# A change to a kernel

A Trainium2 kernel in raw Bass. Each change is traced through the code before it is run; then its result is given, and at the end why.

## The inputs

From the reference program:

~~~python
kernel_name = 'mk_adj_resnorm_d2_adj_r2_43e054'
_drawn_inputs = setup_inputs
def setup_inputs(seed: int=0):
    np.random.seed(seed)
    _w = jnp.asarray
    def _rec_inputs():
        import jax
        import jax.numpy as jnp
        _gk = jax.random.key(seed)
        x = -9.806e-05 + 1 * jax.random.normal(jax.random.fold_in(_gk, 1), (4096, 64), jnp.float32)
        _w = (1.0 + jnp.arange(4096, dtype=jnp.float32)) ** (-0.5)
        _w = _w / _w.mean()
        _pij = jnp.clip(0.00195312 * _w[:, None] * _w[None, :], 0.0, 1.0)
        _a = jax.random.uniform(jax.random.fold_in(_gk, 2), (4096, 4096)) < _pij
        adj = _a.astype(jnp.int32)
        return (x, adj)
    x, adj = _rec_inputs()
    def _L0_gnn_setup():
        import jax, jax.numpy as jnp
        import numpy as np
        ALPHA = 0.2
        NEG_BIG = -9000000000000000.0
        key = jax.random.key(seed)
        k1, k2, k3, k4, k5 = jax.random.split(key, 5)
        N, M, F_in, F_out = (4096, 4096, 64, 64)
        item_embs = jax.random.normal(k1, (N, F_in), dtype=jnp.float32)
        entity_embs = jax.random.normal(k2, (M, F_in), dtype=jnp.float32)
        adj = jax.random.randint(k3, (N, M), 0, 2, dtype=jnp.int32)
        W = jax.random.normal(k4, (F_in, F_out), dtype=jnp.float32)
        a = jax.random.normal(k5, (2 * F_out, 1), dtype=jnp.float32)
        return {'item_embs': item_embs, 'entity_embs': entity_embs, 'adj': adj, 'W': W, 'a': a}
    _L0_gnn_all = _L0_gnn_setup()
    _L0_gnn_in = {k: v for k, v in _L0_gnn_all.items() if k in ('entity_embs', 'W', 'a')}
    del _L0_gnn_all
    def _L1_gnn_setup():
        import jax, jax.numpy as jnp
        import numpy as np
        N = 4096
        F_IN = 64
        F_OUT = 64
        ALPHA = 0.2
        NEG_INF = -9000000000000000.0
        key = jax.random.key(seed)
        k1, k2, k3, k4 = jax.random.split(key, 4)
        h = jax.random.normal(k1, (N, F_IN), dtype=jnp.float32)
        adj = jax.random.randint(k2, (N, N), 0, 2, dtype=jnp.int32)
        W = jax.random.normal(k3, (F_OUT, F_IN), dtype=jnp.float32) * (1.0 / np.sqrt(F_IN))
        a = jax.random.normal(k4, (2 * F_OUT,), dtype=jnp.float32) * (1.0 / np.sqrt(2 * F_OUT))
        return {'h': h, 'adj': adj, 'W': W, 'a': a}
    _L1_gnn_all = _L1_gnn_setup()
    _L1_gnn_in = {k: v for k, v in _L1_gnn_all.items() if k in ('W', 'a')}
    del _L1_gnn_all
    return {'x': x, 'adj': adj, 'L0_gnn_entity_embs': _L0_gnn_in['entity_embs'], 'L0_gnn_W': _L0_gnn_in['W'], 'L0_gnn_a': _L0_gnn_in['a'], 'L1_gnn_W': _L1_gnn_in['W'], 'L1_gnn_a': _L1_gnn_in['a']}
def setup_inputs(seed=0):
    import zlib
    import numpy as np
    out = dict(_drawn_inputs(seed))
    spreads = {}
    factors = {}
    for name, (base, spread) in spreads.items():
        noise = np.random.default_rng([zlib.crc32(name.encode()), seed]).standard_normal(out[name].shape)
        drawn = base * np.exp(spread * noise) if base else spread * noise
        out[name] = jnp.asarray(drawn.astype(out[name].dtype))
    for name, factor in factors.items():
        out[name] = (out[name] * factor).astype(out[name].dtype)
    return out
~~~

## The kernel

This version passes the check below. Parts that the changes do not touch are left out, as marked.

~~~python
from contextlib import ExitStack
import concourse.bass as bass
from concourse import mybir
ALU = mybir.AluOpType
ACT = mybir.ActivationFunctionType
AX = mybir.AxisListType
F32 = mybir.dt.float32
BF16 = mybir.dt.bfloat16
I32 = mybir.dt.int32
U8 = mybir.dt.uint8
P = 128
SLOPE = 0.2
EPS = 1e-5
SHRINK = 2.0 ** -40
BIG = 2.0 ** 60
def two_attention_layers(nc, adj, eT, xT, w0T, a0, w1, w1T, a1, out):
    F, N = xT.shape
    T = N // P
    GT = 8
    G = T // GT
    GW = GT * P
    C = -(-N // 3)
    CHUNKS = [(c, min(c + C, N)) for c in range(0, N, C)]
    BANK = 512
# ... lines 25 to 30 stand in the diff
            return ctx.enter_context(nc.sbuf_tensor(name, shape, dt))
        def sem(name):
            return ctx.enter_context(nc.semaphore(name))
        absent = sb("absent", [P, 2 * GT, N], BF16)
        edges = sb("edges", [P, 3, C], I32)
        d_row = sb("d_row", [P, N], F32)
        s_row = sb("s_row", [P, 2, GW], F32)
        probs = sb("probs", [P, 2, GW], F32)
        nodes = sb("nodes", [P, T, VW], F32)
        entities = sb("entities", [P, T, VW], F32)
# ... lines 41 to 67 stand in the diff
        w0T_sb, w1_sb, w1T_sb = tmp_b[0:F, 0, :], tmp_b[0:F, 1, :], tmp_b[0:F, 3, :]
        a_sb = tmp_b[0:F, 2, 0:4].rearrange("f (l c) -> f l c", l=2)
        a_rep = tmp_a[0:F, 0:4, :].rearrange("f (l h) c -> f l (h c)", l=2)
        sum_rep = tmp_a[0:VW, 0:2, :].rearrange("f a b -> f (a b)")
# ... lines 72 to 78 stand in the diff
        misc = ctx.enter_context(nc.psum_tensor("misc", [P, 2, BANK], F32))
        eT_sb = absent[0:F, GT:GT + 2, :].rearrange("p a b -> p (a b)").bitcast(F32)
        xT_sb = absent[0:F, GT + 2:GT + 4, :].rearrange("p a b -> p (a b)").bitcast(F32)
        spare = probs[:, 0, :].bitcast(U8).rearrange("p (s c) -> p s c", s=2)
        weights_in = sem("weights_in")
# ... lines 84 to 86 left out
        chunk_masked = sem("chunk_masked")
        consts_made = sem("consts_made")
        ones_made = sem("ones_made")
# ... lines 90 to 96 left out
        node_kept = sem("node_kept")
        sum_col_done = sem("sum_col_done")
        sum_rep_made = sem("sum_rep_made")
        sum_done = sem("sum_done")
        sum_kept = sem("sum_kept")
        cols_made = sem("cols_made")
# ... lines 103 to 114 stand in the diff
        used = sem("used")
        acc_kept = sem("acc_kept")
        acc_turned = sem("acc_turned")
        attended_made = sem("attended_made")
        den_made = sem("den_made")
# ... lines 120 to 123 left out
        tiles_kept = sem("tiles_kept")
# ... lines 125 to 132 left out
        normed = sem("normed")
        stored = sem("stored")
        block = ctx.enter_context(nc.Block())
        def tiles_place(i):
            return (acc, misc)[i // 2 % 2][:, i % 2, 0:4 * VW].rearrange("p (t f) -> p t f", t=4)
        def turned_place(c):
            return misc[0:F, 0 if c < 6 else c - 6, :]
        def turned_sb(c):
            if c < 6:
                return d_row[0:F, c * BANK:(c + 1) * BANK]
            return s_row[0:F, 1, (c - 6) * BANK:(c - 5) * BANK]
        def node1_places(c):
            if c < 6:
                return misc[:, 1, :], misc[:, 0, 0:8]
            return work[0][:, (c - 6) * BANK:(c - 5) * BANK], acc[:, c - 6, 0:8]
# ... lines 148 to 150 left out
        def _(sp):
            for to, frm in ((w0T_sb, w0T), (a_sb[:, 0, :], a0), (w1_sb, w1), (a_sb[:, 1, :], a1),
                            (w1T_sb, w1T)):
                sp.dma_start(to, frm).then_inc(weights_in, 16)
            sp.dma_start(eT_sb, eT).then_inc(eT_in, 16)
            def load_tile(layer, t, first):
                for c, (a, b) in enumerate(CHUNKS):
                    if not first:
                        sp.wait_ge(chunk_masked, 3 * T * layer + 3 * t + c - 2)
                    sp.dma_start(edges[:, c, 0:b - a], adj[bass.ds(t * P, P), a:b]
# ... lines 161 to 163 left out
            with sp.Fori(1, T) as t:
                load_tile(0, t, False)
            with sp.Fori(0, T) as t:
                load_tile(1, t, False)
            for g in range(G):
                sp.wait_ge(normed, G + g + 1)
# ... lines 170 to 173 left out
        def _(pool):
            steps = [0]
            def mine(ins):
                steps[0] += 1
                ins.then_inc(pool_step, 1)
                pool.wait_ge(pool_step, steps[0])
# ... lines 180 to 186 stand in the diff
                if layer == 0:
# ... lines 188 to 194 stand in the diff
            def diagonal(layer, g):
                n = layer * G + g
                if n >= 2:
                    pool.wait_ge(scored, T * (n - 1))
# ... lines 199 to 206 stand in the diff
                width = F // 2
                while width > 1:
                    mine(pool.tensor_tensor(tmp_a[:, :, 0:width], rows[:, :, 0:width],
                                            rows[:, :, width:2 * width], ALU.add))
                    rows, width = tmp_a, width // 2
                mine(pool.tensor_tensor(stats[:, stat, :], rows[:, :, 0], rows[:, :, 1], ALU.add))
            def finish(layer, g):
                n = layer * G + g
                here = nodes[:, g * GT:(g + 1) * GT, 0:F]
                to = results[layer][:, g * GT:(g + 1) * GT, 0:F]
                pool.wait_ge(attended_made, n + 1)
                pool.wait_ge(sum_kept, layer + 1)
                mine(pool.tensor_tensor(
                    tmp_a[:, :, :], value_sum[:, 0:F].unsqueeze(1).to_broadcast([P, GT, F]),
                    wide(empty[:, n % 2, :]), ALU.mult))
                mine(pool.tensor_tensor(tmp_b[:, :, :], attended[:, :, 0:F], tmp_a[:, :, :], ALU.add))
                pool.wait_ge(den_made, 2 * (n + 1))
                mine(pool.tensor_tensor(tmp_a[:, :, :], tmp_b[:, :, :], wide(dens[:, 1, :]), ALU.mult))
                h, other = tmp_a, tmp_b
                if layer == 0:
                    mine(pool.tensor_tensor(tmp_b[:, :, :], tmp_a[:, :, :], here, ALU.add))
                    h, other = tmp_b, tmp_a
                pool.tensor_scalar(other[:, :, :], h[:, :, :], 0.0, None, ALU.min).then_inc(neg_made, 1)
                mine(pool.tensor_scalar(h[:, :, :], h[:, :, :], 0.0, -1.0, ALU.max, ALU.add))
                pool.wait_ge(neg_exped, n + 1)
                mine(pool.tensor_tensor(h[:, :, :], h[:, :, :], other[:, :, :], ALU.add))
                mine(pool.tensor_tensor(to, here, h[:, :, :], ALU.add))
                row_sums(to, 0)
                mine(pool.tensor_scalar(stats[:, 1, :], stats[:, 0, :], 1.0 / F, None, ALU.mult))
                mine(pool.tensor_tensor(to, to, wide(stats[:, 1, :]), ALU.subtract))
                mine(pool.tensor_tensor(tmp_b[:, :, :], to, to, ALU.mult))
                row_sums(tmp_b, 2)
# ... lines 239 to 252 stand in the diff
        @block.scalar
        def _(act):
            def mask_chunk(layer, t, k, c):
                a, b = CHUNKS[c]
                act.wait_ge(chunk_in[c], 16 * T * layer + 16 * (t + 1))
                nc.scalar.activation(absent[:, k, a:b], edges[:, c, 0:b - a],
# ... lines 259 to 265 stand in the diff
                               .rearrange("p a f -> p (a f)"))
                nc.scalar.activation(probs[:, slot, :], work[slot][:, :], ACT.Exp,
                                     bias=d_col[:, layer, bass.ds(jt, 1)]).then_inc(exped, 1)
            def keep_node1(c):
                tiles = slice(4 * c, 4 * c + 4)
                act.wait_ge(node_done, 8 + c + 1)
                d_all, got = node1_places(c)
                got = got.rearrange("p (t c) -> p t c", t=4)
                ins = nc.scalar.mul(d_row[:, c * BANK:(c + 1) * BANK], d_all, -SHRINK)
                if c >= 6:
# ... lines 276 to 299 stand in the diff
            def keep_acc(n):
                act.wait_ge(used, T * (n + 1))
                if n > 0:
                    act.wait_ge(normed, n)
                for b in range(2):
                    nc.scalar.copy(acc_sb[:, b * BANK:(b + 1) * BANK],
                                   acc[0:VW, b, :]).then_inc(acc_kept, 1)
            def keep_attended(n):
                act.wait_ge(acc_turned, n + 1)
                nc.scalar.copy(attended[:, :, :].rearrange("p (a k) f -> p a (k f)", a=2),
                               misc[:, :, 0:4 * VW]).then_inc(attended_made, 1)
# ... lines 311 to 315 left out
            def group(layer, g):
# ... lines 317 to 320 left out
                if incoming and nxt >= 2:
                    act.wait_ge(filled, T * (nxt - 1))
                def six(q, after):
                    for i in range(SIX):
                        exp_step(layer, g, q * SIX + i, i % 2, n > 0 or "start" not in after or i > 1)
# ... lines 326 to 335 left out
                if n == G - 1:
                    after = {at + 2: c for c, at in enumerate(TURN_AT)}
                    for q in range(1, LEAD // SIX):
# ... lines 339 to 341 left out
                    for jt in range(LEAD, T):
                        exp_step(layer, g, jt, jt % 2, True)
                        if jt in after:
                            keep_node1(after[jt])
                    return
                later = {}
                if g > 0:
                    later[3] = (lambda: exp_neg(layer, g - 1),)
                if g + 1 < G:
                    later[5] = (lambda: keep_spread(n + 1),)
# ... lines 352 to 370 stand in the diff
            mask_tile(0)
            with act.Fori(1, 3) as k:
                mask_tile(k)
            for k in range(3, 7):
                mask_tile(k)
# ... lines 376 to 386 stand in the diff
                keep_attended(layer * G + G - 1)
                exp_neg(layer, G - 1)
                if layer == 0:
                    keep_node1(6)
                    keep_node1(7)
                    keep_last_cols()
# ... lines 393 to 403 stand in the diff
                                  ALU.mult).then_inc(reps_made, 1)
            dve.wait_ge(consts_made, 1)
            for i in range(2):
                dve.tensor_copy(w_wide[:, i, 0:F], ident[0:F, 0:F])
            dve.wait_ge(weights_done, 1)
            for layer in range(2):
                dve.tensor_copy(w_rep[layer], misc[0:F, 0, layer * P:(layer + 1) * P])
            dve.tensor_copy(w_cols[:, 0:1], misc[0:F, 0, P:P + 1])
            dve.tensor_copy(w_cols[:, 1:2], misc[0:F, 0, 2 * P + 1:2 * P + 2])
            dve.tensor_copy(w_wide[:, 0, F:VW], misc[0:F, 0, 0:1])
            dve.tensor_copy(w_wide[:, 1, F:VW],
                            misc[0:F, 0, 2 * P:2 * P + 1]).then_inc(weights_kept, 1)
            dve.tensor_copy(turner[0:F, 0:F], w1T_sb).then_inc(row_turner_made, 1)
            dve.memset(turner[0:F, F:VW], 0.0).then_inc(row_turner_made, 1)
            dve.memset(turner[F:VW, 0:F], 0.0).then_inc(row_turner_made, 1)
# ... lines 419 to 476 stand in the diff
                dve.wait_ge(attended_made, n + 1)
                dve.scalar_tensor_tensor(out=dens[:, 0, :], in0=empty[:, n % 2, :], scalar=float(N),
                                         in1=attended[:, :, F], op0=ALU.mult,
                                         op1=ALU.add).then_inc(den_made, 1)
                dve.wait_ge(den_made, 2 * n + 1)
                dve.reciprocal(dens[:, 1, :], dens[:, 0, :]).then_inc(den_made, 1)
            def row_sums(layer, g, second):
                n = layer * G + g
                if not second:
                    dve.wait_ge(y_made, layer + 1)
                    dve.tensor_reduce(stats[:, 0, :], results[layer][:, g * GT:(g + 1) * GT, 0:F], AX.X,
                                      ALU.add).then_inc(mean_made, 1)
                else:
                    dve.wait_ge(square_made, layer + 1)
                    dve.tensor_reduce(stats[:, 2, :], tmp_a[:, :, :], AX.X,
# ... lines 492 to 495 left out
            def spread_sum(layer):
                dve.wait_ge(sum_col_done, layer + 1)
                dve.tensor_scalar(sum_rep, ones[0:VW, :], acc[0:VW, 0, 0:1], None,
                                  ALU.mult).then_inc(sum_rep_made, 1)
            finish_steps = [0]
            def mine(ins):
                finish_steps[0] += 1
                ins.then_inc(finish_step, 1)
                dve.wait_ge(finish_step, finish_steps[0])
            def wide(column, width=F):
                return column.unsqueeze(2).to_broadcast([P, GT, width])
            def finish_last(layer):
                n = layer * G + G - 1
                here = nodes[:, (G - 1) * GT:T, 0:F]
                to = results[layer][:, (G - 1) * GT:T, 0:F]
                all_alike = s_row[:, (n + 1) % 2, 0:GT * F].rearrange("p (k f) -> p k f", k=GT)
                mine(dve.tensor_tensor(
                    all_alike, value_sum[:, 0:F].unsqueeze(1).to_broadcast([P, GT, F]),
                    wide(empty[:, n % 2, :]), ALU.mult))
                denominator(layer, G - 1)
                mine(dve.tensor_tensor(tmp_b[:, :, :], attended[:, :, 0:F], all_alike, ALU.add))
                dve.wait_ge(den_made, 2 * (n + 1))
                mine(dve.tensor_tensor(tmp_a[:, :, :], tmp_b[:, :, :], wide(dens[:, 1, :]), ALU.mult))
                h, other = tmp_a, tmp_b
                if layer == 0:
                    mine(dve.tensor_tensor(tmp_b[:, :, :], tmp_a[:, :, :], here, ALU.add))
                    h, other = tmp_b, tmp_a
                dve.tensor_scalar(other[:, :, :], h[:, :, :], 0.0, None, ALU.min).then_inc(neg_made, 1)
                mine(dve.scalar_tensor_tensor(out=h[:, :, :], in0=h[:, :, :], scalar=0.0, in1=here,
                                              op0=ALU.max, op1=ALU.add))
                dve.wait_ge(neg_exped, n + 1)
                dve.scalar_tensor_tensor(out=to, in0=other[:, :, :], scalar=-1.0, in1=h[:, :, :],
# ... lines 528 to 530 left out
                mine(dve.tensor_scalar(stats[:, 1, :], stats[:, 0, :], 1.0 / F, None, ALU.mult))
                mine(dve.tensor_tensor(to, to, wide(stats[:, 1, :]), ALU.subtract))
                dve.tensor_tensor(tmp_a[:, :, :], to, to, ALU.mult).then_inc(square_made, 1)
                row_sums(layer, G - 1, True)
                dve.wait_ge(var_made, layer + 1)
                dve.tensor_scalar(stats[:, 3, :], stats[:, 2, :], 1.0 / F, EPS, ALU.mult,
                                  ALU.add).then_inc(spread_var_made, 1)
                dve.wait_ge(last_scale_made, layer + 1)
                dve.tensor_tensor(to, to, wide(stats[:, 1, :]), ALU.mult).then_inc(normed, 1)
            CUTS = [0, C, 5 * BANK, 6 * BANK, N]
            for layer in range(2):
                if layer == 0:
                    for c in range(N // BANK):
                        dve.wait_ge(node_done, c + 1)
                        dve.tensor_scalar(d_row[:, c * BANK:(c + 1) * BANK],
                                          work[c // 2 % 2][:, c % 2 * BANK:(c % 2 + 1) * BANK],
                                          -SHRINK, None, ALU.mult).then_inc(node_kept, 1)
                    dve.wait_ge(node_kept, 8)
                    for k in range(GT):
                        for c, (a, b) in enumerate(CHUNKS):
# ... lines 551 to 557 stand in the diff
                for g in range(G):
                    n = layer * G + g
                    dve.wait_ge(spread_kept, n + 1)
                    for jt in range(T):
# ... lines 562 to 573 stand in the diff
                                keep_turned(TURN_AT.index(jt))
                            if jt == T - 13:
                                dve.wait_ge(node_kept, 8 + 3)
                            if jt == T - 5:
                                dve.wait_ge(node_kept, 8 + 5)
                            if T - 13 <= jt:
                                piece, k = divmod(jt - (T - 13), GT)
                                lowest_of_piece(G, k, piece, CUTS[piece], CUTS[piece + 1])
                if layer == 0:
                    dve.wait_ge(node_kept, 8 + 6)
                    for k in range(5, GT):
                        lowest_of_piece(G, k, 1, CUTS[1], CUTS[2])
                finish_last(layer)
                if layer == 0:
                    keep_turned(6)
                    keep_turned(7)
                    for k in range(GT):
                        lowest_of_piece(G, k, 2, CUTS[2], CUTS[3], True)
                    dve.wait_ge(node_kept, 8 + 8)
                    for k in range(GT):
# ... lines 594 to 604 stand in the diff
                pe.matmul(misc[0:F, 0, layer * P:(layer + 1) * P], w, a_rep[:, layer, :],
                          start=True, stop=True)
            for layer, w in ((0, w0T_sb), (1, w1_sb)):
                last = pe.matmul(misc[0:F, 0, 2 * P + layer:2 * P + layer + 1], w,
                                 a_sb[:, layer, 0:1], start=True, stop=True)
            last.then_inc(weights_done, 1)
            pe.wait_ge(weights_kept, 1)
            pe.wait_ge(eT_in, 16)
            def entity_rows():
                for c in range(N // BANK):
                    if c >= 4:
                        pe.wait_ge(node_kept, c - 3)
                    pe.matmul(work[c // 2 % 2][:, c % 2 * BANK:(c % 2 + 1) * BANK], w_rep[0],
                              eT_sb[:, c * BANK:(c + 1) * BANK],
                              start=True, stop=True).then_inc(node_done, 1)
            def tiles():
                for i in range(16):
                    if i == 8:
                        pe.wait_ge(xT_in, 16)
                    if i >= 4:
                        pe.wait_ge(tiles_kept, i - 3)
                    for t in range(4):
                        at = (i % 8 * 4 + t) * P
                        last = pe.matmul(tiles_place(i)[:, t, :],
                                         (eT_sb, xT_sb)[i // 8][:, at:at + P],
                                         w_wide[:, i // 8, :], start=True, stop=True)
                    last.then_inc(tiles_done, 1)
            def turn_nodes(c):
                pe.wait_ge(normed, c // 2 + 1)
                if c == 0:
                    pe.wait_ge(consts_made, 1)
                if 0 < c < 7:
                    pe.wait_ge(node_kept, 8 + c)
                pe.wait_ge(attended_made, G - 1 if c < 6 else G)
                pe.wait_ge(lowest_made, G)
                for i in range(4):
                    last = pe.transpose(turned_place(c)[:, i * P:(i + 1) * P],
                                        nodes[:, 4 * c + i, 0:F], ident[:, :])
                last.then_inc(turned_done, 1)
            def node1(c):
                pe.wait_ge(turned_kept, c + 1)
                d_all, got = node1_places(c)
                last = pe.matmul(d_all, w_rep[1], turned_sb(c),
                                 start=True, stop=True)
                if c < 6:
                    last = node1_cols(c)
                last.then_inc(node_done, 1)
            def node1_cols(c):
                got = node1_places(c)[1]
                for i in range(4):
                    last = pe.matmul(got[:, 2 * i:2 * i + 2], turned_sb(c)[:, i * P:(i + 1) * P],
                                     w_cols[:, :], start=True, stop=True)
                return last
            def sum_values(layer):
                if layer == 0:
# ... lines 660 to 666 stand in the diff
                last.then_inc(sum_col_done, 1)
            def spread_values(layer):
                pe.wait_ge(sum_rep_made, layer + 1)
                pe.wait_ge(row_turner_made, 4)
                pe.matmul(acc[:, 1, 0:VW], sum_rep,
                          ident[0:VW, 0:VW] if layer == 0 else turner[:, :],
                          start=True, stop=True).then_inc(sum_done, 1)
            def spread(n):
# ... lines 675 to 677 left out
                if n == G:
                    pe.wait_ge(node_kept, 8 + 9)
                for b in range(2):
                    last = pe.matmul(misc[:, b, :], ones[:, :],
# ... lines 682 to 719 stand in the diff
                for b in range(2):
                    if first and n > 0:
                        pe.wait_ge(acc_kept, 2 * n - 1 + b)
                    last = pe.matmul(acc[0:VW, b, :], values_now[:, slot, :],
                                     probs[:, slot, b * BANK:(b + 1) * BANK],
                                     start=first, stop=False, skip_group_check=True)
# ... lines 726 to 731 stand in the diff
                    if n < G:
                        last = pe.transpose(to, mine, ident[0:VW, 0:VW])
                    else:
                        last = pe.matmul(to, mine, turner[:, :], start=True, stop=True)
                last.then_inc(acc_turned, 1)
            def steps(n, a, b):
# ... lines 738 to 744 stand in the diff
                if layer == 0:
                    sum_values(layer)
                    spread_values(layer)
                    spread(0)
                else:
# ... lines 750 to 780 stand in the diff
                        if at in tasks:
# ... lines 782 to 789 stand in the diff
                        turn_nodes(c)
                    for c in (6, 7):
                        node1(c)
                    node1_cols(6)
                    node1_cols(7).then_inc(node_done, 1)
def kernel(x, adj, L0_gnn_entity_embs, L0_gnn_W, L0_gnn_a, L1_gnn_W, L1_gnn_a):
# ... lines 796 to 802 left out
    given = {
        "adj": _np.asarray(adj),
        "eT": e.T, "xT": x.T,
        "w0T": w0.T, "a0": _np.asarray(L0_gnn_a).reshape(2, -1).T,
        "w1": w1, "w1T": w1.T, "a1": _np.asarray(L1_gnn_a).reshape(2, -1).T,
# ... lines 808 to 817 left out
~~~

## The check

Each version is built for the chip and then run in the instruction-level simulator with its race detector on. The run must end, and the outputs must be finite and agree with the reference within bounds. A version can fail by a data race, a semaphore race, a deadlock, NaN or inf, wrong values, a read of memory that it has not written, or a refusal by the build. The simulator fills memory that was never written with NaN and refuses most reads of bytes that still belong to an earlier tile.

## Change 1, to the kernel above

~~~diff
--- before.py
+++ after.py
@@ -25,6 +25,8 @@
     VW = F + 1
     SIX = 6
     LEAD = 3 * GT
+    SEARCH = 27
+    PIECE = -(-N * GT // SEARCH)
     TURN_AT = (6, 10, 14, 18, 22, 26)
     with ExitStack() as ctx:
         def sb(name, shape, dt):
@@ -41,27 +43,25 @@
         values = [entities, nodes]
         results = [nodes, entities]
         values_now = sb("values_now", [P, 2, VW], F32)
-        unused = sb("unused", [P, C + C // 8], U8)
-        u_rows = sb("u_rows", [P, GW], BF16)
+        unused = sb("unused", [P, C], U8)
+        u_row = sb("u_row", [P, GW], F32)
         attended = sb("attended", [P, GT, VW], F32)
         tmp = sb("tmp", [P, 2, GT, F], F32)
         tmp_a, tmp_b = tmp[:, 0, :, :], tmp[:, 1, :, :]
-        acc_sb = tmp[0:VW, :, :, :].rearrange("p a k f -> p (a k f)")
+        tmp_flat = tmp[:, :, :, :].rearrange("p a k f -> p (a k f)")
+        acc_sb = tmp_flat[0:VW, :]
         ident = sb("ident", [P, P], F32)
-        ident_b = sb("ident_b", [P, P], BF16)
         minus_big = sb("minus_big", [P, P], BF16)
         ones = sb("ones", [P, P], F32)
-        pick = sb("pick", [P, P], BF16)
         value_sum = sb("value_sum", [P, VW], F32)
         d_col = sb("d_col", [P, 2, T], F32)
         nd8_col = sb("nd8_col", [P, 2, T], F32)
-        s_col = sb("s_col", [P, 2, T], F32)
-        s8_col = sb("s8_col", [P, 2, T], F32)
-        low = sb("low", [P, 4, GT], F32)
+        s_col = sb("s_col", [P, T], F32)
+        s8_col = sb("s8_col", [P, T], F32)
+        low = sb("low", [P, GT, 5], F32)
         lowest = sb("lowest", [P, GT], F32)
         empty = sb("empty", [P, 2, GT], F32)
-        guards = sb("guards", [P, 4, GT], F32)
-        u_parts = sb("u_parts", [P, GT, 3], BF16)
+        guards = sb("guards", [P, 3, GT], F32)
         dens = sb("dens", [P, 2, GT], F32)
         stats = sb("stats", [P, 4, GT], F32)
         half_neg = sb("half_neg", [P, GT], F32)
@@ -72,7 +72,7 @@
         w_rep = [tmp_b[0:F, 4:6, :].rearrange("f a b -> f (a b)"),
                  sb("w_rep", [F, P], F32)[:, :]]
         w_cols = sb("w_cols", [F, 2], F32)
-        w_wide = sb("w_wide", [F, 2, VW], F32)
+        w_wide = attended[0:F, 0:2, :]
         turner = sb("turner", [VW, VW], F32)
         work = [ctx.enter_context(nc.psum_tensor(f"work{i}", [P, GW], F32)) for i in range(2)]
         acc = ctx.enter_context(nc.psum_tensor("acc", [P, 2, BANK], F32))
@@ -103,12 +103,13 @@
         row_low = sem("row_low")
         lowest_made = sem("lowest_made")
         pool_step = sem("pool_step")
-        parts_made = sem("parts_made")
+        u_made = sem("u_made")
+        u_diag_made = sem("u_diag_made")
+        u_done = sem("u_done")
+        u_kept = sem("u_kept")
         diag_made = sem("diag_made")
         spread_done = sem("spread_done")
         spread_kept = sem("spread_kept")
-        rows_done = sem("rows_done")
-        rows_kept = sem("rows_kept")
         filled = sem("filled")
         scored = sem("scored")
         exped = sem("exped")
@@ -180,7 +181,6 @@
             mine(pool.memset(ident[:, :], 0.0))
             mine(pool.affine_select(out=ident[:, :], in_=ident[:, :], compare_op=ALU.not_equal,
                                     fill=1.0, base=0, pattern=[[-1, P]], channel_multiplier=1))
-            mine(pool.tensor_copy(ident_b[:, :], ident[:, :]))
             mine(pool.tensor_scalar(minus_big[:, :], ident[:, :], -BIG, None, ALU.mult))
             pool.memset(half_neg[:, :], -0.5).then_inc(consts_made, 1)
             def columns(layer):
@@ -188,7 +188,7 @@
                     pool.wait_ge(tiles_kept, 16)
                 else:
                     pool.wait_ge(node_kept, 8 + 9)
-                mine(pool.tensor_scalar(s8_col[:, layer, :], s_col[:, layer, :], 1 - SLOPE, None,
+                mine(pool.tensor_scalar(s8_col[:, :], s_col[:, :], 1 - SLOPE, None,
                                         ALU.mult))
                 pool.tensor_scalar(nd8_col[:, layer, :], d_col[:, layer, :], -(1 - SLOPE), None,
                                    ALU.mult).then_inc(cols_made, 1)
@@ -199,8 +199,16 @@
                 pool.tensor_tensor(
                     s_row[:, n % 2, :].rearrange("p (k q) -> p k q", k=GT),
                     ident[:, :].unsqueeze(1).to_broadcast([P, GT, P]),
-                    s8_col[:, layer, g * GT:(g + 1) * GT].unsqueeze(2).to_broadcast([P, GT, P]),
+                    s8_col[:, g * GT:(g + 1) * GT].unsqueeze(2).to_broadcast([P, GT, P]),
                     ALU.mult).then_inc(diag_made, 1)
+            def u_diagonal(n):
+                pool.wait_ge(u_made, n + 1)
+                pool.wait_ge(sum_done, n // G + 1)
+                pool.tensor_tensor(
+                    tmp_flat.rearrange("p (k q) -> p k q", k=GT),
+                    ident[:, :].unsqueeze(1).to_broadcast([P, GT, P]),
+                    guards[:, 2, :].unsqueeze(2).to_broadcast([P, GT, P]),
+                    ALU.mult).then_inc(u_diag_made, 1)
             def wide(column):
                 return column.unsqueeze(2).to_broadcast([P, GT, F])
             def row_sums(rows, stat):
@@ -239,14 +247,18 @@
                 mine(pool.tensor_scalar(stats[:, 3, :], stats[:, 2, :], 1.0 / F, EPS, ALU.mult, ALU.add))
                 mine(pool.tensor_tensor(stats[:, 1, :], stats[:, 3, :], half_neg[:, :], ALU.pow))
                 pool.tensor_tensor(to, to, wide(stats[:, 1, :]), ALU.mult).then_inc(normed, 1)
+                pool.wait_ge(normed, n + 1)
             for layer in range(2):
                 columns(layer)
                 diagonal(layer, 0)
+                u_diagonal(layer * G)
                 for g in range(G):
                     if g + 1 < G:
                         diagonal(layer, g + 1)
                     if g > 0:
                         finish(layer, g - 1)
+                    if g + 1 < G:
+                        u_diagonal(layer * G + g + 1)
                 pool.wait_ge(spread_var_made, layer + 1)
                 pool.tensor_tensor(stats[:, 1, :], stats[:, 3, :], half_neg[:, :],
                                    ALU.pow).then_inc(last_scale_made, 1)
@@ -259,7 +271,7 @@
                                      ACT.Relu, bias=1.0, scale=-1.0).then_inc(chunk_masked, 1)
             def exp_step(layer, g, jt, slot, wait_used):
                 n = layer * G + g
-                act.wait_ge(scored, n * T + jt + 1)
+                act.wait_ge(filled, n * T + jt + 1)
                 if wait_used:
                     act.wait_ge(used, n * T + jt - 1)
                 nc.scalar.copy(values_now[:, slot, :], values[layer][:, bass.ds(jt, 1), :]
@@ -276,24 +288,25 @@
                     ins.then_inc(node_kept, 1)
                     return
                 nc.scalar.copy(d_col[:, 1, tiles], got[:, :, 0])
-                nc.scalar.copy(s_col[:, 1, tiles], got[:, :, 1]).then_inc(node_kept, 1)
+                nc.scalar.copy(s_col[:, tiles], got[:, :, 1]).then_inc(node_kept, 1)
             def keep_last_cols():
                 act.wait_ge(node_done, 8 + 9)
                 for c in (6, 7):
                     tiles = slice(4 * c, 4 * c + 4)
                     got = node1_places(c)[1].rearrange("p (t c) -> p t c", t=4)
                     nc.scalar.copy(d_col[:, 1, tiles], got[:, :, 0])
-                    last = nc.scalar.copy(s_col[:, 1, tiles], got[:, :, 1])
+                    last = nc.scalar.copy(s_col[:, tiles], got[:, :, 1])
                 last.then_inc(node_kept, 1)
             def keep_spread(n):
                 act.wait_ge(spread_done, n + 1)
                 nc.scalar.copy(s_row[:, n % 2, :], misc[:, :, :].rearrange("p a b -> p (a b)")
                                ).then_inc(spread_kept, 1)
-            def keep_rows(n):
-                act.wait_ge(rows_done, n + 1)
-                at = 64 * (n % 2)
-                nc.scalar.copy(u_rows[at:at + 3, :], misc[0:3, :, :].rearrange("p a b -> p (a b)")
-                               ).then_inc(rows_kept, 1)
+            def keep_u(n):
+                act.wait_ge(u_done, n + 1)
+                if n > 0:
+                    act.wait_ge(scored, T * n)
+                nc.scalar.copy(u_row[:, :], misc[:, :, :].rearrange("p a b -> p (a b)")
+                               ).then_inc(u_kept, 1)
             def keep_sum(layer):
                 act.wait_ge(sum_done, layer + 1)
                 nc.scalar.copy(value_sum[:, :], acc[:, 1, 0:VW]).then_inc(sum_kept, 1)
@@ -352,19 +365,17 @@
                 six(1, later)
                 with act.Fori(2, GT // 2) as q:
                     six(q, {})
-                with act.Fori(LEAD // 2, T // 2 - 1) as q:
+                with act.Fori(LEAD // 2, T // 2) as q:
                     for i in range(2):
                         exp_step(layer, g, q * 2 + i, i, True)
-                exp_step(layer, g, T - 2, 0, True)
                 if g + 1 < G:
-                    keep_rows(n + 1)
-                exp_step(layer, g, T - 1, 1, True)
+                    keep_u(n + 1)
             def keep_tiles(i):
                 tiles = slice(i % 8 * 4, i % 8 * 4 + 4)
-                to, col = ((entities, d_col), (nodes, s_col))[i // 8]
+                to, col = ((entities, d_col[:, 0, :]), (nodes, s_col))[i // 8]
                 act.wait_ge(tiles_done, i + 1)
                 nc.scalar.copy(to[:, tiles, 0:F], tiles_place(i)[:, :, 0:F])
-                nc.scalar.copy(col[:, 0, tiles], tiles_place(i)[:, :, F]).then_inc(tiles_kept, 1)
+                nc.scalar.copy(col[:, tiles], tiles_place(i)[:, :, F]).then_inc(tiles_kept, 1)
             def mask_tile(k):
                 for c in range(3):
                     mask_chunk(0, k, k, c)
@@ -376,11 +387,11 @@
                 for i in range(4 * k - 12, 4 * k - 8):
                     keep_tiles(i)
             mask_tile(7)
-            act.wait_ge(ones_made, 7)
+            act.wait_ge(ones_made, 3)
             for layer in range(2):
                 keep_spread(layer * G)
                 keep_sum(layer)
-                keep_rows(layer * G)
+                keep_u(layer * G)
                 for g in range(G):
                     group(layer, g)
                 keep_acc(layer * G + G - 1)
@@ -393,11 +404,8 @@
         @block.vector
         def _(dve):
             dve.memset(ones[:, :], 1.0).then_inc(ones_made, 1)
-            dve.memset(pick[:, :], 0.0).then_inc(ones_made, 1)
-            dve.memset(u_rows[:, :], 0.0).then_inc(ones_made, 1)
-            dve.wait_ge(ones_made, 3)
-            dve.memset(pick[0:3, :], 1.0).then_inc(ones_made, 1)
-            dve.memset(pick[64:67, :], 1.0).then_inc(ones_made, 1)
+            dve.memset(low[:, :, :], BIG).then_inc(row_low, 1)
+            dve.wait_ge(ones_made, 1)
             dve.wait_ge(weights_in, 16 * 5)
             for layer in range(2):
                 dve.tensor_scalar(a_rep[:, layer, :], ones[0:F, :], a_sb[:, layer, 1:2], None,
@@ -419,58 +427,62 @@
             dve.memset(turner[F:VW, F:VW], 1.0).then_inc(row_turner_made, 1)
             dve.memset(entities[:, :, F:VW], 1.0).then_inc(ones_made, 1)
             dve.memset(nodes[:, :, F:VW], 1.0).then_inc(ones_made, 1)
-            pieces = [0]
+            pieces = [1]
             def lowest_of_piece(n, k, piece, start, end, probs_free=False):
                 dve.wait_ge(chunk_masked, 3 * (n * GT + k) + -(-end // C))
-                if pieces[0] > probs_free:
-                    dve.wait_ge(row_low, pieces[0] - probs_free)
+                dve.wait_ge(row_low, max(1, pieces[0] - probs_free))
                 out = spare[:, pieces[0] % 2, :] if probs_free else unused
                 dve.tensor_tensor_reduce(
                     out=out[:, 0:end - start], in0=absent[:, (n % 2) * GT + k, start:end],
                     in1=d_row[:, start:end], scale=1.0, scalar=BIG, op0=ALU.add, op1=ALU.min,
-                    accum_out=low[:, piece, k:k + 1]).then_inc(row_low, 1)
+                    accum_out=low[:, k, piece:piece + 1]).then_inc(row_low, 1)
                 pieces[0] += 1
-            def lowest_of_group(count):
-                for piece in range(1, count):
-                    dve.wait_ge(row_low, pieces[0])
-                    before = low[:, 0, :] if piece == 1 else lowest[:, :]
-                    ins = dve.tensor_tensor(lowest[:, :], before, low[:, piece, :], ALU.min)
-                    if piece < count - 1:
-                        ins.then_inc(row_low, 1)
-                        pieces[0] += 1
-                ins.then_inc(lowest_made, 1)
+            def search(n, jt):
+                step = jt - 2
+                at, end = step * PIECE, min((step + 1) * PIECE, GT * N)
+                while at < end:
+                    k, start = divmod(at, N)
+                    stop = min(N, start + end - at)
+                    lowest_of_piece(n, k, step - k * N // PIECE, start, stop)
+                    at += stop - start
+            def lowest_of_group(n):
+                dve.wait_ge(row_low, pieces[0])
+                dve.tensor_reduce(lowest[:, :], low[:, :, :], AX.X, ALU.min).then_inc(lowest_made, 1)
+                dve.wait_ge(lowest_made, n + 1)
+                dve.memset(low[:, :, :], BIG).then_inc(row_low, 1)
+                pieces[0] += 1
             guard_steps = [0]
             def guard(layer, g):
                 n = layer * G + g
-                s = s_col[:, layer, g * GT:(g + 1) * GT]
-                highest, m, u, rest = (guards[:, i, :] for i in range(4))
+                s = s_col[:, g * GT:(g + 1) * GT]
+                highest, m, u = (guards[:, i, :] for i in range(3))
                 def mine(ins):
                     guard_steps[0] += 1
                     ins.then_inc(guard_step, 1)
                     dve.wait_ge(guard_step, guard_steps[0])
                 dve.wait_ge(lowest_made, n + 1)
                 if n >= 1:
-                    dve.wait_ge(rows_done, n)
+                    dve.wait_ge(u_diag_made, n)
                 dve.tensor_scalar(empty[:, n % 2, :], lowest[:, :], 0.5, None,
                                   ALU.is_gt).then_inc(empty_made, 1)
                 mine(dve.scalar_tensor_tensor(out=highest, in0=lowest[:, :], scalar=-1.0 / SHRINK,
                                               in1=s, op0=ALU.mult, op1=ALU.add))
                 mine(dve.scalar_tensor_tensor(out=m, in0=highest, scalar=SLOPE, in1=highest,
                                               op0=ALU.mult, op1=ALU.max))
-                dve.scalar_tensor_tensor(out=u_parts[:, :, 0], in0=s, scalar=SLOPE, in1=m,
-                                         op0=ALU.mult, op1=ALU.subtract)
-                mine(dve.scalar_tensor_tensor(out=u, in0=s, scalar=SLOPE, in1=m,
-                                              op0=ALU.mult, op1=ALU.subtract))
-                dve.tensor_tensor(u_parts[:, :, 1], u, u_parts[:, :, 0], ALU.subtract)
-                mine(dve.tensor_tensor(rest, u, u_parts[:, :, 0], ALU.subtract))
-                dve.tensor_tensor(u_parts[:, :, 2], rest, u_parts[:, :, 1],
-                                  ALU.subtract).then_inc(parts_made, 1)
+                dve.scalar_tensor_tensor(out=u, in0=s, scalar=SLOPE, in1=m,
+                                         op0=ALU.mult, op1=ALU.subtract).then_inc(u_made, 1)
             def score_step(layer, g, jt):
                 n = layer * G + g
                 step = n * T + jt
-                dve.wait_ge(filled, step + 1)
+                if step >= 2:
+                    dve.wait_ge(exped, step - 1)
+                if jt == 0:
+                    dve.wait_ge(u_done, n + 1)
+                if jt == 2:
+                    dve.wait_ge(u_kept, n + 1)
+                u = u_row[:, :] if jt >= 2 else misc[:, :, :].rearrange("p a b -> p (a b)")
                 dve.scalar_tensor_tensor(out=work[jt % 2][:, :], in0=s_row[:, n % 2, :],
-                                         scalar=nd8_col[:, layer, jt:jt + 1], in1=work[jt % 2][:, :],
+                                         scalar=nd8_col[:, layer, jt:jt + 1], in1=u,
                                          op0=ALU.max, op1=ALU.add).then_inc(scored, 1)
             def denominator(layer, g):
                 n = layer * G + g
@@ -551,7 +563,7 @@
                             lowest_of_piece(0, k, c, a, b, True)
                         if k == 6:
                             spread_sum(0)
-                    lowest_of_group(3)
+                    lowest_of_group(0)
                     dve.wait_ge(tiles_kept, 16)
                     guard(0, 0)
                 dve.wait_ge(cols_made, layer + 1)
@@ -562,12 +574,10 @@
                         score_step(layer, g, jt)
                         if g > 0 and jt == 6:
                             denominator(layer, g - 1)
-                        if g + 1 < G and 2 <= jt < 2 + LEAD:
-                            k, c = divmod(jt - 2, 3)
-                            lowest_of_piece(n + 1, k, c, *CHUNKS[c])
-                        if g + 1 < G and jt == 2 + LEAD:
-                            lowest_of_group(3)
-                        if g + 1 < G and jt == 3 + LEAD:
+                        if g + 1 < G and 2 <= jt < 2 + SEARCH:
+                            search(n + 1, jt)
+                        if g + 1 < G and jt == 1 + SEARCH:
+                            lowest_of_group(n + 1)
                             guard(layer, g + 1)
                         if n == G - 1:
                             if jt in TURN_AT:
@@ -594,11 +604,11 @@
                         lowest_of_piece(G, k, 3, CUTS[3], CUTS[4], True)
                         if k == 4:
                             spread_sum(1)
-                    lowest_of_group(4)
+                    lowest_of_group(G)
                     guard(1, 0)
         @block.tensor
         def _(pe):
-            pe.wait_ge(ones_made, 5)
+            pe.wait_ge(ones_made, 1)
             pe.wait_ge(weights_in, 16 * 5)
             pe.wait_ge(reps_made, 2)
             for layer, w in ((0, w0T_sb), (1, w1_sb)):
@@ -660,7 +670,7 @@
                     pe.wait_ge(tiles_kept, 16)
                 else:
                     pe.wait_ge(node_kept, 8 + 9)
-                pe.wait_ge(ones_made, 7)
+                pe.wait_ge(ones_made, 3)
                 for t in range(T):
                     last = pe.matmul(acc[0:VW, 0, 0:1], values[layer][:, t, :], ones[:, 0:1],
                                      start=(t == 0), stop=(t == T - 1))
@@ -682,38 +692,20 @@
                                      s_row[:, n % 2, b * BANK:(b + 1) * BANK],
                                      start=True, stop=True)
                 last.then_inc(spread_done, 1)
-            def rows(n):
-                pe.wait_ge(parts_made, n + 1)
+            def spread_u(n):
+                pe.wait_ge(u_diag_made, n + 1)
                 pe.wait_ge(spread_kept, n + 1)
+                for b in range(2):
+                    last = pe.matmul(misc[:, b, :], ones[:, :],
+                                     tmp_flat[:, b * BANK:(b + 1) * BANK], start=True, stop=True)
+                last.then_inc(u_done, 1)
+            def fill(n, jt, slot):
+                pe.wait_ge(scored, n * T + jt + 1)
                 for k in range(GT):
-                    last = pe.matmul(misc[0:3, k // 4, (k % 4) * P:(k % 4 + 1) * P],
-                                     u_parts[:, k, :], ident_b[:, :], start=True, stop=True)
-                last.then_inc(rows_done, 1)
-            def fill_masks_first(n, slot):
-                for k in range(GT):
-                    pe.wait_ge(chunk_masked, 3 * (n * GT + k) + 1)
-                    pe.matmul(work[slot][:, k * P:(k + 1) * P],
-                              absent[:, (n % 2) * GT + k, slot * P:(slot + 1) * P],
-                              minus_big[:, :], start=(k % 4 == 0), stop=False,
-                              skip_group_check=True)
-            def fill_rows_last(n, slot):
-                mine = slice(64 * (n % 2), 64 * (n % 2) + 64)
-                for b in range(2):
-                    cols = slice(b * BANK, (b + 1) * BANK)
-                    last = pe.matmul(work[slot][:, cols], pick[mine, :], u_rows[mine, cols],
-                                     start=False, stop=True, skip_group_check=True)
-                last.then_inc(filled, 1)
-            def fill(n, jt, slot):
-                pe.wait_ge(exped, n * T + jt - 1)
-                mine = slice(64 * (n % 2), 64 * (n % 2) + 64)
-                for b in range(2):
-                    cols = slice(b * BANK, (b + 1) * BANK)
-                    pe.matmul(work[slot][:, cols], pick[mine, :], u_rows[mine, cols],
-                              start=True, stop=False)
-                    for k in range(4 * b, 4 * b + 4):
-                        last = pe.matmul(work[slot][:, k * P:(k + 1) * P],
-                                         absent[:, (n % 2) * GT + k, bass.ds(jt * P, P)],
-                                         minus_big[:, :], start=False, stop=(k % 4 == 3))
+                    last = pe.matmul(work[slot][:, k * P:(k + 1) * P],
+                                     absent[:, (n % 2) * GT + k, bass.ds(jt * P, P)],
+                                     minus_big[:, :], start=False, stop=True,
+                                     skip_group_check=True)
                 last.then_inc(filled, 1)
             def use(n, jt, slot, first):
                 pe.wait_ge(exped, n * T + jt + 1)
@@ -726,6 +718,9 @@
                 last.then_inc(used, 1)
             def turn_acc(n):
                 pe.wait_ge(acc_kept, 2 * (n + 1))
+                if n % G < G - 1:
+                    pe.wait_ge(u_kept, n + 2)
+                    pe.wait_ge(scored, T * (n + 1) + 2)
                 for k in range(GT):
                     to = misc[:, k // 4, (k % 4) * VW:(k % 4 + 1) * VW]
                     mine = acc_sb[:, k * P:(k + 1) * P]
@@ -738,7 +733,7 @@
                 with pe.Fori(a // 2, b // 2) as q:
                     for i in range(2):
                         fill(n, q * 2 + i, i)
-                        use(n, q * 2 + i - 2, i, False)
+                        use(n, q * 2 + i - 1, 1 - i, False)
             entity_rows()
             tiles()
             for layer in range(2):
@@ -750,31 +745,22 @@
                     sum_values(layer)
                     spread(G)
                     spread_values(layer)
+                spread_u(layer * G)
+                pe.wait_ge(sum_kept, layer + 1)
                 for g in range(G):
                     n = layer * G + g
-                    if g == 0:
-                        fill_masks_first(n, 0)
-                        fill_masks_first(n, 1)
-                        rows(n)
-                        pe.wait_ge(rows_kept, n + 1)
-                        fill_rows_last(n, 0)
-                        fill_rows_last(n, 1)
-                        pe.wait_ge(sum_kept, layer + 1)
-                    else:
-                        pe.wait_ge(rows_kept, n + 1)
-                        for jt in range(2):
-                            fill(n, jt, jt)
-                            use(n - 1, T - 2 + jt, jt, False)
-                    for jt in range(2, 4):
-                        fill(n, jt, jt % 2)
-                        use(n, jt - 2, jt % 2, jt == 2)
+                    fill(n, 0, 0)
+                    if g > 0:
+                        use(n - 1, T - 1, 1, False)
+                    fill(n, 1, 1)
+                    use(n, 0, 0, True)
                     tasks = {4: (turn_acc, n - 1)} if g > 0 else {}
                     if g + 1 < G:
-                        tasks[12], tasks[T - 2] = (spread, n + 1), (rows, n + 1)
+                        tasks[12], tasks[T - 2] = (spread, n + 1), (spread_u, n + 1)
                     if n == G - 1:
                         for c, at in enumerate(TURN_AT):
                             tasks[at], tasks[at + 2] = (turn_nodes, c), (node1, c)
-                    done = 4
+                    done = 2
                     for at in sorted({*tasks, T}):
                         if at > done:
                             steps(n, done, at)
@@ -782,8 +768,7 @@
                             task, what = tasks[at]
                             task(what)
                         done = at
-                for jt in range(T - 2, T):
-                    use(layer * G + G - 1, jt, jt % 2, False)
+                use(layer * G + G - 1, T - 1, 1, False)
                 turn_acc(layer * G + G - 1)
                 if layer == 0:
                     for c in (6, 7):
~~~

### Trace

1. Hunks in order.
- SEARCH = 27 and PIECE are added.
- `unused` shrinks. `u_rows` becomes the fp32 `u_row`. `tmp_flat` is added. `ident_b`, `pick` and `u_parts` go. `s_col` and `s8_col` lose the layer axis, `low` becomes [P, GT, 5], `guards` has 3 rows, and `w_wide` aliases `attended`.
- Semaphores `u_made`, `u_diag_made`, `u_done`, `u_kept` replace `parts_made`, `rows_done`, `rows_kept`.
- Pool gains `u_diagonal`, and `finish` ends with a wait on `normed`.
- Scalar: exp waits on `filled`; `keep_u` replaces `keep_rows`.
- Vector: `low` memset, `search`, a one-reduce `lowest_of_group`, a shorter `guard`; `score_step` writes `work` from `s_row` and u.
- Tensor: `spread_u` replaces `rows`; `fill` adds only the masks, with start=False; `use` lags fill by one.

2. Space, in bytes per partition.
- absent 131072, edges 16392, d_row 16384, s_row and probs 8192 each, nodes and entities 8320 each: 196872.
- values_now 520, unused 1366, u_row 4096, attended 2080, tmp 4096: 209030.
- ident 512, minus_big 256, ones 512, value_sum 260, d_col 256, nd8_col 256, s_col 128, s8_col 128: 211338.
- low 160, lowest 32, empty 64, guards 96, dens 64, stats 128, half_neg 32: 211914.
- w_rep 512, w_cols 8, turner 260: 212694.
- The limit is about 208 KiB. Rounding each tensor to 32 bytes adds 138, giving 212832, which only just fits. A coarser rounding might not fit, and the raw allocator's rounding is not printed. This stays a small risk.

3. Search indices. PIECE = ceil(32768/27) = 1214, below the 1366 columns of `unused`. k*N//PIECE gives 0, 3, 6, 10, 13, 16, 20, 23. Tile 2 spans steps 6..10 and tile 5 spans 16..20, so piece reaches 4; tile 7 ends at step 26. All fit the five slots. Step 3 is split: tile 0 columns 3642..4095, then tile 1 from 0 to 759. Unused slots hold BIG from the memset, which is neutral under min.

4. `row_low` count. `pieces = [1]` matches the first memset's increment. `max(1, pieces[0] - probs_free)` gives 1 for the first piece, so the memset has landed. After a group, the reduce waits for all pieces, the second memset waits on `lowest_made`, and the next pieces have probs_free False and wait for that memset. At G, pieces 0 and 1 run before the True ones. The counts agree.

5. Does start=False add onto Vector data? The Trainium skill's PSUM page says Vector writes leave the written bits alone and a matmul without the first flag adds where the bit is set. `entity_rows` writes all four banks of `work` in full, 128 partitions by 512 columns, with start=True, so every bit is set. `node1(6)` and `node1(7)` rewrite both banks of work[0] in full. No later start=True touches `work`. The add is therefore score + (-2^60 or 0), and `skip_group_check=True` is given.

6. Order on `work`. Score step s waits `exped >= s - 1`, so exp s-2 has read the slot. Fill waits `scored`, exp waits `filled`. For steps 0 and 1, Vector itself read the entity rows and then waited `node_kept` 8. At layer 1 it waited `node_kept` 16 before `guard(1, 0)`, after Scalar read work[0]. The removed `chunk_masked` waits on Tensor are covered: Vector waited for all chunks of the group before its scores.

7. Trip through Tensor. Group n: fill 0, use(n-1, 31, slot 1), fill 1, use(n, 0), then fill 2, use 1 and so on. exp jt waits `used >= n*T+jt-1`, which is use jt-2, done before fill jt+1. use(n, 0) needs `acc_kept` of n-1, which needs `used` T*n, already issued. `turn_acc` at 4 now follows use(n, 2). The Scalar lines placing `keep_attended` in that group are left out, so their place is not judged. Vector's `denominator` at jt 6 comes after score 6, so fills 4 to 6 are not held by it.

8. The u chain. Guard runs at jt 28; pool then builds the diagonal. `spread_u` is task 30, after fill 29 and use 28. Scores 29 to 31 do not need it. `keep_u` follows exp 31 and waits for all scores of group n, so the old `u_row` is no longer read. No cycle appears.

9. `tmp` reuse. The first `u_diagonal` waits `sum_done`, so the aliased weights and `sum_rep` have been read. The second waits `u_made` 2; Vector had passed `u_done` 1 first, so Tensor had read the first diagonal. Later ones follow `finish`, closed by `pool.wait_ge(normed, n + 1)`, except `u_diagonal(G + 1)`, which is ordered as the second is. Where the layer has a next group, `keep_acc(n)` comes after `keep_u(n+1)` on Scalar, which saw `u_done`. At layer 1, `finish_last` precedes `guard(1, 0)` on Vector.

10. Single-layer `s_col`. Layer 1 columns are written from jt 8 of group 3; the last layer 0 reader is `guard(0, 3)` in group 2. Pool's `columns(0)` is older still. `s8_col` is rewritten after all layer 0 diagonals were spread. `w_wide` is last read by `tiles`, before any `keep_attended`.

11. `misc`. Scores 0 and 1 read it on Vector; `keep_u` reads it on Scalar, and both may start on the same `u_done`. Does this matter? The Trainium skill says two engines reading one bank and quadrant together collide on the chip, so this is a real hazard there. For memory contents both are reads; every later write is ordered: `turn_acc` waits `u_kept` and `scored, T*(n+1)+2`, and `spread` at 12 comes after fill 11, whose score needed `u_kept`. Whether the simulator reports a read against a read is not shown.

12. Operands. The score step takes two tensor inputs, `s_row` in SBUF and `misc` in PSUM (from jt 2 `u_row` in SBUF instead), and an SBUF scalar. Mask fills are bf16 by bf16, `spread_u` fp32 by fp32. `ones_made` now totals 3, matching the waits of 1 and 3.

13. Weighing. No write is left unordered and no value is lost. The riskiest new access is the shared read of `misc` by Vector and Scalar; its later overwriting is ordered by the waits named in step 11. The read-read bank overlap and the tight SBUF total remain as risks. The forecast is a pass, with a bank conflict as the main alternative.

Verdict before the run: it passes the check (chance of passing: 62 in 100).

### Result

The version failed with a data race.

~~~text
PsumBankConflict: PSUM bank conflict (core 0): Activation READ(misc) and the earlier DVE READ(misc) both use PSUM bank 6, partitions 0-31, and nothing orders them: the earlier instruction is DVE instruction #83 and engine Activation is only synchronized with DVE instructions through #81.
Prior Instruction I-3162 : DVE TensorScalarPtr out=[dt.float32@work1_set:[[1024, 128], [1, 1024]]] in=[dt.float32@s_row_set:[[2048, 128], [1, 1024]], dt.float32@nd8_col_set+1:[[64, 128], [1, 1]], dt.float32@misc_set:[[1024, 128], [1, 1024]]] op0=AluOpType.max reverse0=False op1=AluOpType.add reverse1=False apply_transpose=False is_tensor_scalar_addr=False is_scalar_tensor_tensor=True is_tensor_tensor_scan=False negate_second_output=False  update:S[scored]++1
Current Instruction I-651 : ACT TensorCopy wait:S[u_done]>=1 out=[dt.float32@u_row_set:[[1024, 128], [1, 1024]]] in=[dt.float32@misc_set:[[1024, 128], [1, 1024]]]  update:S[u_kept]++1
~~~

## Trying a fix

Step 11 found it: DVE's score, waiting `u_done`, and Activation's `keep_u`, waiting `S[u_done]>=1`, both read `misc`, here bank 6, partitions 0-31; Activation knows DVE only through #81, not #83. `keep_u(n)` must wait for both direct scores; moving that wait to Vector would circle through `u_kept`.

~~~diff
--- before.py
+++ after.py
@@ -304,6 +304,5 @@
             def keep_u(n):
                 act.wait_ge(u_done, n + 1)
-                if n > 0:
-                    act.wait_ge(scored, T * n)
+                act.wait_ge(scored, T * n + 2)
                 nc.scalar.copy(u_row[:, :], misc[:, :, :].rearrange("p a b -> p (a b)")
                                ).then_inc(u_kept, 1)
~~~

Scores 0 and 1 finish before `keep_u`; score 2 waits `u_kept`, so `scored` rests exactly at T * n + 2. Those two scores need at most `exped` T * n, already issued by Scalar, so no cycle appears, layer starts included. The wait also covers the old readers of `u_row`. Later writes of `misc` remain ordered. A hidden fault, perhaps in left-out lines or in the new accumulation onto Vector data, is the remaining risk. Chance of passing: 77 in 100.

The patched version passed the check.

The pass confirms that no unordered pair was left for the check; the patched version was not run on a chip. The patch cures the fault, giving up the overlap of the copy with the direct scores. "moving that wait to Vector would circle through `u_kept`" is false for `u_kept` awaited at jt 0 with `keep_u`'s old waits: those need only scores up to T * n.

## Why change 1 failed

By the Trainium skill's PSUM page, ScalarE and VectorE reads that overlap in one bank and quadrant are a collision, reads against reads included, and mostly return wrong data, so on a chip `u_row` or the two direct scores could come out wrong where the two reads overlap. Before the change, `keep_rows` on Scalar alone read the u rows in `misc`; `score_step` took its tensor from `work`, which Tensor had filled.

The trace in hindsight. Step 11 found the exact pair, called it a real hazard on the chip, and then set it aside: "For memory contents both are reads; every later write is ordered". That treats a bank conflict as an ordinary memory race, though the PSUM page that the step cited counts reads against reads. The check fails a version for a data race, and the result counts this bank conflict as one. "Whether the simulator reports a read against a read is not shown" was true when written; the message now shows that it does.

Step 13's "no value is lost" does not hold on a chip where the reads overlap, and its forecast of a pass was wrong; the alternative that it named, a bank conflict, is what happened.

The second risk, space in step 2, recounts correctly to 212694 bytes. The failing version got past the build, and the patched version allocates the same tensors.

To carry over. When a change lets Vector and Scalar both read one PSUM bank after the same semaphore, look for a wait that orders the two reads; by the PSUM page of the Trainium skill, two such reads that overlap in one bank and quadrant are a collision in themselves, and an unordered pair can overlap.
